# A change to a kernel

A Trainium2 kernel in raw Bass. Each change is traced through the code before it is run; then its result is given, and at the end why.

## The inputs

From the reference program:

~~~python
kernel_name = 'mk_early_fusion_embed_d1_tok_img768_r4_804004'
~~~

The reference program's inputs, by name, type and shape:

~~~text
x: float32 [64, 3, 64, 64]
x_txt: int32 [64, 77]
mask_BS_i1_0: int32 [64, 77]
pos_BS: int32 [64, 77]
mask_BS_i0_1: int32 [64, 77]
itok_BS_0_3: int32 [64, 77]
itok_BS_0_9: int32 [64, 77]
L0_tok_W: float32 [192, 768]
L0_tok_b: float32 [192]
L0_txt_W_word: float32 [30522, 192]
L0_txt_W_type: float32 [2, 192]
L0_txt_W_pos: float32 [128, 192]
L0_txt_W_match_ent: float32 [2, 192]
L0_txt_W_sf_ent: float32 [4, 192]
L0_txt_W_match_tok: float32 [2, 192]
L0_txt_W_sf_tok: float32 [4, 192]
L0_txt_W_etype: float32 [10, 192]
L0_txt_W_atype_ent: float32 [2, 192]
L0_txt_W_amatch: float32 [4, 192]
L0_txt_ln_gamma: float32 [192]
L0_txt_ln_beta: float32 [192]
L0_attn_w_qkv: float32 [192, 768]
L0_attn_temp: float32 [12, 1]
L0_attn_w_out: float32 [768, 192]
L0_attn_b_out: float32 [192]
L0_ffn_P: float32 [8, 192, 16]
L0_ffn_C: float32 [8, 64, 16]
L0_ffn_W1: float32 [8, 64, 16, 32]
L0_ffn_b1: float32 [8, 64, 32]
L0_ffn_W2: float32 [8, 64, 32, 16]
L0_ffn_b2: float32 [8, 64, 16]
L0_ffn_G1: float32 [128, 64]
L0_ffn_g1b: float32 [64]
L0_ffn_G2: float32 [64, 192]
L0_ffn_g2b: float32 [192]
~~~

## The kernel

This version passes the check below. Parts that the changes do not touch are left out, as marked.

~~~python
from contextlib import ExitStack
import numpy as np
import concourse.bass as bass
from concourse import mybir
from concourse.alu_op_type import AluOpType as ALU
ACT = mybir.ActivationFunctionType
AX = mybir.AxisListType
F32 = mybir.dt.float32
BF16 = mybir.dt.bfloat16
I32 = mybir.dt.int32
B = 64
NI, NT = 16, 77
N = NI + NT
TOK = B * N
D = 192
# ... lines 16 to 18 left out
JJ = 11
# ... lines 20 to 24 left out
CH = INNER // 128
UB = 4
UT = UB * N
ST = 124
SUB = UT // ST
UNITS = B // UB
S, R, M, H, G = 8, 16, 64, 32, 64
E = S * M
# ... lines 33 to 35 left out
EB, KH = M // 16, H // 8
PAIRS = S // 2
BLOCKS = 2 * EB
# ... lines 39 to 70 left out
def wait(eng, sem, value):
    if isinstance(value, int) and value <= 0:
        return
    eng.wait_ge(sem, value)
def dve_gated(tile, duo, piece=1):
    before = sum(d < duo for d in DVE_DUOS)
# ... lines 77 to 79 left out
    before = sum(1 if d in POOL_DUOS else 2 for d in range(duo))
# ... lines 81 to 100 left out
def build(nc, t):
    with ExitStack() as ctx:
        def sem(name):
            return ctx.enter_context(nc.semaphore(name))
        def sb(name, shape, dt=F32):
            return ctx.enter_context(nc.sbuf_tensor(name, shape, dt))
        h0 = nc.dram_tensor("h0_scratch", (TOK, D), F32, kind="Internal").ap()
        h1d = nc.dram_tensor("h1_scratch", (TOK, D), F32, kind="Internal").ap()
        zq = nc.dram_tensor("z_parts", (3, S * R, TOK), BF16, kind="Internal").ap()
        bq = nc.dram_tensor("bias_codes", (S * R, TOK), F32, kind="Internal").ap()
        gq = nc.dram_tensor("gates", (E, TOK), F32, kind="Internal").ap()
        rq = nc.dram_tensor("gate_scales", (S, TOK), F32, kind="Internal").ap()
        ident = sb("ident", [128, 128])
        w1s = sb("w1_stack", [ZROWS, E * H], BF16)
        w2p = sb("w2_pad", [128, S * 16, 32])
# ... lines 116 to 119 left out
        arena = sb("arena", [128, ARENA])
        class Carver:
            def __init__(self, start=0, end=ARENA):
                self.at, self.end = start, end
            def __call__(self, rows, shape, dt=F32):
                words = int(np.prod(shape)) * (2 if dt == BF16 else 4)
                words = -(-words // 4)
                ap = arena[0:rows, self.at:self.at + words]
# ... lines 128 to 146 left out
        w2f = cr(128, [EB, S, KH * R])
# ... lines 148 to 150 left out
        wpos = c1(128, [D])
        wsmall = c1(128, [D])
        rowidx = c1(SMALL, [1])
        iota_i = c1(128, [1], I32)
        iota_f = c1(128, [1])
        widx = c1(TT, [JJ * 4], I32)
        pos_ids = c1(128, [B * NT], I32)
        small_ids = c1(SMALL, [B * NT], I32)
        word_even = c1(TT, [2, 4, D])
        ohp = c1(128, [2, 4, TT])
        ohs = c1(128, [2, 4, TT])
        emb = c1(TT, [2, 4 * D])
        tst = c1(TT, [4, 6])
        tmv = c1(TT, [4, 2])
        tve = c1(TT, [4])
        trs = c1(TT, [4])
        tneg = c1(TT, [4])
        mhalf = c1(TT, [4])
        tgam = c1(TT, [D])
        tbet = c1(TT, [D])
        tout = c1(TT, [2, 4, D])
        img = c1(128, [2, D])
        b1f = c1(32, [EB, 128])
        b2f = c1(128, [PAIRS, R])
        cl = Carver(LATE)
        w1h = cl(128, [3, 2048], BF16)
        b1h = cl(32, [3, 512], BF16)
        wq = cl(DH2, [2, INNER])
        wout = cl(128, [CH, D])
        cl_weights_end = cl.at
        bout = cl(ST, [D])
        tempc = cl(128, [1])
        maskh = cl(128, [CH, HEADS])
        headsel = cl(128, [CH, 128])
        pz = cl(DH2, [2, 128])
        cbd = cl(128, [E])
        cw = Carver(cl.at)
        word_odd = cw(TT, [2, 4, D])
        c2 = Carver(0, LATE)
        wv = c2(128, [CH, UT])
        wsq = c2(128, [CH, UT])
        wpi = c2(128, [CH, UT])
        attended_end = c2.at
        st, mv, ve, nm, nb, rs, xn, xT = {}, {}, {}, {}, {}, {}, {}, {}
        def norm_tiles(k):
            st[k] = c2(ST, [SUB, 6])
            mv[k] = c2(ST, [SUB, 2])
            ve[k] = c2(ST, [SUB])
            nm[k] = c2(ST, [SUB])
            nb[k] = c2(ST, [SUB])
# ... lines 201 to 207 stand in the diff
        w2pi = c2(128, [CH, UT])
        n2 = c2(128, [CH, UB])
        n2m = c2(128, [CH, UB])
        inv = c2(128, [CH, UB])
        lsel = c2(128, [UB, CH, 32])
        lg = c2(128, [N])
        nmax = c2(128, [1])
        pe_ = c2(128, [N])
        psm = c2(128, [1])
        prc = c2(128, [1])
        pix = c2(128, [N + 1])
        pss = c2(128, [1])
        pse = c2(128, [1])
        rsc = c2(128, [CH, UB])
        dots = c2(128, [CH, UB])
        dsc = c2(128, [CH, UB])
        dmi = c2(128, [CH, UB])
        natt = c2(128, [CH, UB])
        attention_end = c2.at
        mh2 = c2(ST, [SUB])
        norm_tiles("G")
        h1 = c2(ST, [SUB, D])
        zf = c2(128, [UT])
        zr = c2(128, [UT])
        zh = c2(128, [3, UT], BF16)
        sc = c2(ST, [SUB, S, M + 8])
        v8 = c2(ST, [SUB, S, 8])
        v4 = c2(ST, [SUB, S, 8])
        mr = c2(ST, [SUB, S, M + 8])
        sd = c2(ST, [SUB, E])
        se = c2(ST, [SUB, E])
        gu = c2(ST, [SUB, E])
        vd = c2(ST, [SUB, S, 4])
        vx = c2(ST, [SUB, S, 4])
# ... lines 242 to 247 stand in the diff
        c3 = Carver()
        gst = c3(128, [2, PAIRS, TN])
        zst = c3(ZROWS, [2, PAIRS, TN], BF16)
        assert c3.at <= attended_end
        hid = c3(128, [2, 2, TN])
        code = c3(128, [TN])
        y1 = c3(G + 1, [TN])
        biased = c3(128, [TN])
        space0 = c3(128, [PAIRS, TN])
        assert c3.at <= attention_end
        bias_t = c3(128, [TN])
        scale_t = c3(128, [TN])
        h1t = c3(ST, [TSUB, D])
        outt = c3(ST, [2, TSUB, D])
        late_spaces = [c3(128, [PAIRS, TN]) for _ in range(SPACES - EARLY_SPACES)]
        assert c3.at <= LATE
        cg = Carver(ct.at, cl_weights_end)
        space1, space2 = cg(128, [PAIRS, TN]), cg(128, [PAIRS, TN])
        ce = Carver(cl.at)
        space3 = ce(128, [PAIRS, TN])
        spaces = [space0, space1, space2, space3] + late_spaces
        assert len(spaces) == SPACES
        s_w = sem("weights_loaded")
        s_w1f, s_w2f, s_b2f = sem("w1_raw_loaded"), sem("w2_raw_loaded"), sem("b2_raw_loaded")
        s_const = sem("pool_constants")
        s_cstd = sem("dve_constants")
        s_zero = sem("constants_zeroed")
        s_wc, s_ws = sem("w1_cast_to_part"), sem("w1_rest_taken")
        s_bc = sem("b2_placed")
        s_w2c = sem("w2_placed")
        s_stack = sem("w1_stack_written")
        s_xt = sem("patches_loaded")
        s_tf, s_tl, s_gb = sem("first_text_loaded"), sem("text_ids_loaded"), sem("gamma_beta_loaded")
        s_pad = sem("padding_zeroed")
        s_ix = sem("word_ids_loaded")
        s_tneg, s_xm = sem("means_negated"), sem("mean_taken_off")
        s_word = [sem(f"words_gathered{q}") for q in range(4)]
        s_oh, s_tps, s_emb, s_tst = sem("onehots_made"), sem("table_rows_summed"), sem("emb_summed"), sem("text_stats")
        s_tmv, s_tve, s_trs, s_tn = sem("text_moments"), sem("text_var_eps"), sem("text_rstd"), sem("text_normed")
        s_tmul, s_to = sem("text_scaled"), sem("text_ready")
        s_todma = [sem("text_stored0"), sem("text_stored1")]
        s_ips, s_iev = sem("image_summed"), sem("image_copied")
        s_idma = [sem("image_stored0"), sem("image_stored1")]
# ... lines 291 to 297 stand in the diff
        s_nb = {k: sem(f"mean_term_{k}") for k in "AG"}
        s_rs = {k: sem(f"rstd_{k}") for k in "AG"}
        s_nmean = {k: sem(f"mean_negated_{k}") for k in "AG"}
        s_xn = {k: sem(f"normed_{k}") for k in "AG"}
        s_tp = {k: sem(f"transposed_{k}") for k in "AG"}
        s_xt_ = {k: sem(f"xT_copied_{k}") for k in "AG"}
        s_wp = sem("w_product")
        s_wv, s_wsq = sem("w_copied"), sem("w_squared")
        s_nm, s_inv, s_L = sem("norms_floored"), sem("norms_inverted"), sem("head_weights")
        s_lg, s_lt, s_lm, s_pe = sem("logits"), sem("logits_tempered"), sem("logits_max"), sem("logits_exp")
        s_pr, s_pi, s_ps, s_pse, s_pix = (sem("pi_recip"), sem("pi_made"), sem("pi_sum"), sem("pi_sum_eps"),
                                          sem("pi_complete"))
        s_pb = sem("pi_spread")
        s_wpi, s_rsc = sem("w_pi"), sem("pi_scale_copied")
        s_w2pi = sem("w2_pi")
        s_dt, s_ds, s_dm, s_na = sem("dots_summed"), sem("dots_scaled"), sem("dots_negated"), sem("neg_attn")
        s_o, s_hp, s_h1, s_h1d = sem("attended"), sem("out_product"), sem("h1_ready"), sem("h1_stored")
        s_z, s_zf, s_z1, s_zr, s_z2, s_z3, s_zd = (sem("z_product"), sem("z_copied"), sem("z_part1"), sem("z_rest"),
                                                   sem("z_part2"), sem("z_part3"), sem("z_stored"))
        s_sp, s_sc, s_v8, s_v4, s_mr = (sem("scores"), sem("scores_copied"), sem("top8"), sem("top4"),
                                        sem("chosen_marked"))
        s_sd, s_se, s_gu, s_gs, s_gr = (sem("scores_shifted"), sem("scores_exp"), sem("gates_raw"),
                                        sem("top4_summed"), sem("gate_scales_made"))
        s_vd, s_vx = sem("top4_shifted"), sem("top4_exp")
        s_rp, s_rt, s_rd = sem("gate_scales_transposed"), sem("gate_scales_copied"), sem("gate_scales_stored")
        s_gt, s_gc, s_gd = sem("gates_transposed"), sem("gates_copied"), sem("gates_stored")
        s_gl = [sem(f"gates_loaded{q}") for q in range(2)]
        s_zl = [sem(f"codes_loaded{q}") for q in range(2)]
        s_ones = sem("one_rows_set")
        s_hp1, s_hid = sem("hidden_product"), sem("hidden_gelu")
        s_gat, s_pg = sem("hidden_gated"), sem("hidden_gated_by_pool")
        s_code = sem("chunk_decoded")
        s_f1, s_y1, s_f2, s_out = sem("g1_product"), sem("g1_gelu"), sem("g2_product"), sem("out_added")
        s_h1l, s_od = sem("h1_loaded"), [sem("out_stored0"), sem("out_stored1")]
        def wait_apart(eng, *waits):
            held = [(sm, v if isinstance(v, int) else eng.to_reg(v)) for sm, v in waits]
            if any(not isinstance(v, int) for _, v in held):
                eng.wait_ge(s_const, 1)
            for sm, v in held:
                wait(eng, sm, v)
        def duo_banks(duo):
            low = bank_of((duo, 0))
            assert duo not in WRAPS
            return ring[:, low:low + 2, 0:TN]
        def duo_bank(duo, k):
            return ring[:, bank_of((duo, k)), 0:TN]
        def gt_bank(s):
            return banks[s]
        def chunk(s, hb, k):
            return (s * KH + k) * EB + hb
        h0_b = h0.rearrange("(b n) d -> b n d", b=B)
        h0_u = h0.rearrange("(u s p) d -> u p s d", s=SUB, p=ST)
# ... lines 350 to 356 left out
        def units_first(ap, e):
            return ap.rearrange("p (e k m h) -> p e k h m", e=EB, k=KH, m=16)[:, e]
        def stacked(ap, e):
            return ap.rearrange("p (k h e m) -> p e k h m", e=EB, k=KH, m=16)[:, e]
        def word(jj):
            return (word_even, word_odd)[jj % 2][:, jj // 2 % 2]
        def normed(rows=TT):
            return ring[0:rows, 4:6, 0:2 * D]
# ... lines 365 to 376 left out
            eng.wait_ge(s_w2c, 1)
        def has(u):
            return not isinstance(u, int) or 0 <= u < UNITS
        def stage2_over(eng):
            eng.wait_ge(s_stack, 16 * 9)
            wait(eng, s_h1d, 16 * UNITS)
            wait(eng, s_zd, 48 * UNITS)
            wait(eng, s_gd, 16 * UNITS)
            wait(eng, s_bd, 16 * UNITS)
            wait(eng, s_rd, 16 * UNITS)
        block = ctx.enter_context(nc.Block())
        @block.sync
        def _(sp):
            sp.dma_start(widx, t["word_ids"]).then_inc(s_ix, 16)
            sp.dma_start(rowidx, t["row_index"]).then_inc(s_tf, 16)
            early, late = slice(0, EARLY), slice(EARLY, B * NT)
            sp.dma_start(small_ids[:, early], t["small_ids"][:, early]).then_inc(s_tf, 16)
            sp.dma_start(pos_ids[:, early], t["pos_ids"][0:1, early].to_broadcast([128, EARLY])).then_inc(s_tf, 16)
            sp.dma_start(wpos, t["w_pos"]).then_inc(s_tf, 16)
            sp.wait_ge(s_pad, 1)
            sp.dma_start(wsmall[0:SMALL], t["w_small"]).then_inc(s_tf, 16)
            sp.dma_start(tgam, t["gamma"][0:1, :].to_broadcast([TT, D])).then_inc(s_gb, 16)
            sp.dma_start(tbet, t["beta"][0:1, :].to_broadcast([TT, D])).then_inc(s_gb, 16)
            sp.dma_start(small_ids[:, late], t["small_ids"][:, late]).then_inc(s_tl, 16)
            sp.dma_start(pos_ids[:, late],
                         t["pos_ids"][0:1, late].to_broadcast([128, B * NT - EARLY])).then_inc(s_tl, 16)
            sp.dma_start(wtok, t["tok_w"].rearrange("(c p) e -> p c e", p=128)).then_inc(s_xt, 16)
            sp.dma_start(tokb[0:1], t["tok_b"]).then_inc(s_xt, 16)
            sp.dma_start(xt, t["x"].rearrange("(c p) n -> p c n", p=128)).then_inc(s_xt, 16)
            for s in range(S):
                sp.dma_start(b1f[KH * s:KH * s + KH],
                             t["b1"][16 * s:16 * s + 16].rearrange("(e k) x -> k e x", e=EB)).then_inc(s_w1f, 16)
            sp.dma_start(b2f, t["b2"]).then_inc(s_b2f, 16)
            sp.dma_start(g1w[:], t["g1"]).then_inc(s_w, 16)
            sp.dma_start(g1b[:], t["g1b"]).then_inc(s_w, 16)
            sp.dma_start(g2w[0:G], t["g2"]).then_inc(s_w, 16)
            sp.dma_start(g2w[G:G + 1], t["g2b"]).then_inc(s_w, 16)
            for h in range(2):
                sp.dma_start(wq[:, h], t["w_qkv"][DH2 * h:DH2 * h + DH2]).then_inc(s_w2l, 16)
            sp.dma_start(wout, t["w_out"].rearrange("(c p) e -> p c e", p=128)).then_inc(s_w2l, 16)
            sp.dma_start(bout, t["b_out"][0:1, :].to_broadcast([ST, D])).then_inc(s_w2l, 16)
            for h in range(2):
                sp.dma_start(pz[:, h], t["pz"][DH2 * h:DH2 * h + DH2]).then_inc(s_w2l, 16)
            sp.wait_ge(s_zero, 1)
            for b in range(UB):
                sp.dma_start(tempc[32 * b:32 * b + HEADS], t["temp"]).then_inc(s_w2l, 16)
            for s in range(S):
                sp.dma_start(cbd[R * s:R * s + R, M * s:M * s + M], t["ct"][R * s:R * s + R]).then_inc(s_w2l, 16)
            def store_text(jj, par):
                wait_apart(sp, (s_to, jj + 1))
# ... lines 427 to 448 stand in the diff
            def store_h1(u):
                wait_apart(sp, (s_h1, 2 * (u + 1)))
                sp.dma_start(h1_u[u], h1).then_inc(s_h1d, 16)
            def store_codes(u):
                wait_apart(sp, (s_z3, u + 1))
                for p in range(3):
                    sp.dma_start(zq[p, :, bass.ds(u * UT, UT)], zh[:, p]).then_inc(s_zd, 16)
            def store_gates(u):
                wait_apart(sp, (s_gc, SUB * (u + 1)))
                sp.dma_start(gq_w[:, :, bass.ds(u * UT, UT)], gh).then_inc(s_gd, 16)
            def store_bias(u):
                wait_apart(sp, (s_bt, u + 1))
                sp.dma_start(bq[:, bass.ds(u * UT, UT)], bt).then_inc(s_bd, 16)
            def store_scales(u):
                wait_apart(sp, (s_rt, u + 1))
# ... lines 464 to 471 stand in the diff
                if has(u3):
# ... lines 473 to 478 stand in the diff
                    load_xr(n1)
            pass_sp(-2)
            stage1_over(sp)
            for i in range(-1, UNITS + 1):
                pass_sp(i)
            def load_codes(tile, half):
                for i in range(6):
                    sp.dma_start(zst[R * i:R * i + R, half],
                                 zq_r[ZP[i], half, :, :, bass.ds(tile * TN, TN)]).then_inc(s_zl[half], 16)
            def load_gates(tile, o):
                for h in range(2):
                    sp.dma_start(gst[64 * h:64 * h + 64, o],
                                 gq_r[o, :, :, bass.ds(tile * TN, TN)]).then_inc(s_gl[o], 16)
            sp.wait_ge(s_h1, 2 * UNITS)
            sp.wait_ge(s_zd, 48 * (UNITS - 2))
            sp.wait_ge(s_gd, 16 * (UNITS - 3))
            load_codes(0, 0)
            load_gates(0, 0)
            pass_sp(UNITS + 1)
            load_codes(0, 1)
            load_gates(0, 1)
            pass_sp(UNITS + 2)
            pass_sp(UNITS + 3)
            pass_sp(UNITS + 4)
            stage2_over(sp)
            def load_bias(tile):
                wait_apart(sp, (s_cb, tile))
                sp.dma_start(bias_t, bq[:, bass.ds(tile * TN, TN)]).then_inc(s_bl, 16)
                sp.dma_start(scale_t, rq[:, bass.ds(tile * TN, TN)].unsqueeze(1).to_broadcast([S, R, TN])).then_inc(s_bl, 16)
            def load_h1(tile):
                wait_apart(sp, (s_out, TSUB // 2 * tile))
                sp.dma_start(h1t, h1_t[tile]).then_inc(s_h1l, 16)
            def store_out(tile, par):
                wait_apart(sp, (s_out, TSUB // 2 * (tile + 1)))
                sp.dma_start(out_t[tile], outt[:, par]).then_inc(s_od[par], 16)
            load_h1(0)
            load_bias(0)
            for par in range(2):
                sp.sem_inc(s_od[par], 16)
            def refill(tile, o):
                wait_apart(sp, (s_hp1, 2 * DUOS * (tile - 1) + DUOS * (o + 1)))
                load_codes(tile, o)
                last = DUOS // 2 * (o + 1) - 1
                wait_apart(sp, (s_gat, dve_gated(tile - 1, last)), (s_pg, pool_gated(tile - 1, last)))
                load_gates(tile, o)
            refill(1, 0)
            refill(1, 1)
            for i in range(0, (TILES - 2) // 2):
                for k in range(2):
                    tile = 2 * i + 1 + k
# ... lines 529 to 540 left out
        def _(pool):
# ... lines 542 to 578 left out
            for jj in range(2, JJ):
                text_rstd(jj)
                if jj + 4 < JJ:
# ... lines 582 to 586 left out
            def rstd(k, u, eps):
                wait_apart(pool, (s_mv[k], u + 1), (s_xn[k], u))
# ... lines 589 to 603 left out
            def shift(u, s):
                pool.wait_ge(s_v8, SUB * u + s + 1)
                wait(pool, s_se, SUB * (u - 1) + s + 1)
                p_.tensor_tensor(sd[:, s].rearrange("p (a b) -> p a b", a=S), sc[:, s, :, 0:M],
                                 v8[:, s, :, 0:1].to_broadcast([ST, S, M]), ALU.subtract).then_inc(s_sd, 1)
# ... lines 609 to 617 left out
            def residual_biased(u):
                pool.wait_ge(s_xr, 16 * (u + 1))
                wait(pool, s_h1, 2 * u)
                p_.tensor_tensor(xb, xr, bout.unsqueeze(1).to_broadcast([ST, SUB, D]), ALU.add).then_inc(s_xb, 1)
            def pass_pool(i):
                n2, u0, u1, u2 = i + 2, i, i - 1, i - 2
# ... lines 624 to 633 left out
                if has(n2):
                    rstd("A", n2, EPS_LN)
                if has(u0):
                    residual_biased(u0)
# ... lines 638 to 642 left out
                if has(n2):
                    mean_term("A", n2)
# ... lines 645 to 655 left out
            pool.wait_ge(s_w2l, 16 * (6 + UB + S))
# ... lines 657 to 660 left out
            pool.wait_ge(s_sd, SUB * UNITS)
            p_.memset(y1[G:G + 1], 1.0).then_inc(s_ones, 1)
            def gate_duo(tile, duo):
                quad, block, k, j = parts(duo)
                if duo == first_pool[block // EB]:
                    pool.wait_ge(s_gl[block // EB], 32 * (tile + 1))
                if tile == 0 and duo == min(d for d in POOL_DUOS if d >= FIRST_LATE):
                    stage2_over(pool)
                if first_of_quad(duo, POOL_DUOS):
                    wait(pool, s_code, QUADS * tile + quad - SPACES + 1)
                pool.wait_ge(s_hid, banks_gelu(tile, duo))
                p_.tensor_tensor(spaces[quad % SPACES][:, j:j + 2], hid[:, POOL_DUOS.index(duo) % 2],
                                 gst[:, block // EB, j:j + 2], ALU.mult).then_inc(s_pg, 1)
            def scale_code(tile):
                pool.wait_ge(s_ba, tile + 1)
                p_.tensor_tensor(code, biased, scale_t, ALU.mult).then_inc(s_cb, 1)
            first_pool = [min(d for d in POOL_DUOS if d >= DUOS // 2 * o) for o in range(2)]
            def pool_tile(tile, first):
                for duo in POOL_DUOS:
                    gate_duo(tile, duo)
                    if duo == BIAS_AFTER and not first:
                        scale_code(tile - 1)
            pool_tile(0, True)
            for tile in range(1, TILES):
                pool_tile(tile, False)
            scale_code(TILES - 1)
        @block.scalar
        def _(act):
            a_ = nc.scalar
            def image(k):
                act.wait_ge(s_ips, k + 1)
                wait(act, s_idma[k % 2], 16 * (k // 2))
                a_.copy(img[:, k % 2], banks[2 + k % 2][:, 0:D]).then_inc(s_iev, 1)
                act.wait_ge(s_iev, k + 1)
                act.dma_start(h0_b[8 * k:8 * k + 8, 0:NI, :], img[:, k % 2]).then_inc(s_idma[k % 2], 16)
            def mean_off(jj):
                act.wait_ge(s_tneg, jj + 1)
                wait(act, s_to, jj)
                for bb in range(4):
                    out = normed()[:, bb // 2, D * (bb % 2):D * (bb % 2) + D]
                    last = a_.activation(out, emb[:, jj % 2, D * bb:D * bb + D], ACT.Identity,
                                         bias=tneg[:, bb:bb + 1])
                last.then_inc(s_xm, 1)
            def b2_placed():
                for o in range(2):
                    rows = slice(64 * o, 64 * o + 64)
                    last = a_.copy(b2p[rows, :, 16 * o:16 * o + 16], b2f[rows])
                last.then_inc(s_bc, 1)
            def stack_part(i):
                act.dma_start(w1s[R * i:R * i + R].rearrange("r (s x) -> r s x", s=S),
# ... lines 711 to 718 stand in the diff
                if jj < 4:
                    image(2 * jj)
                    image(2 * jj + 1)
                if jj == 3:
                    act.wait_ge(s_ips, 8)
                    act.dma_start(w1f, t["w1"]).then_inc(s_w1f, 16)
                if jj == 7:
                    act.wait_ge(s_w1f, 16 * (S + 1))
                    for e in range(EB):
                        a_.copy(stacked(w1h[:, 0], e), units_first(w1f, e))
                    a_.copy(b1h[:, 0].rearrange("p (h x) -> p h x", h=8),
                            b1f.rearrange("p e (m h) -> p h (e m)", h=8)).then_inc(s_wc, 1)
                    act.wait_ge(s_b2f, 16)
                    act.wait_ge(s_zero, 1)
                    b2_placed()
                if jj == 10:
                    act.wait_ge(s_w2f, 16 * 2 * EB * EB)
                    w2v = w2f.rearrange("p g (j o) (k r) -> p g o j k r", o=2, r=R)
                    w2o = w2p[:].rearrange("p (j o k g) c -> p g o j k c", j=PAIRS, o=2, k=KH)
                    for g in range(EB):
                        for o in range(2):
                            last = a_.copy(w2o[:, g, o, :, :, 16 * o:16 * o + 16], w2v[:, g, o])
                    last.then_inc(s_w2c, 1)
                if jj == 9:
                    act.wait_ge(s_ws, 1)
                    a_.copy(w1h[:, 1], w1r)
                    a_.copy(b1h[:, 1], b1r).then_inc(s_wc, 1)
            stage1_over(act)
            def norm(k, u, src):
                act.wait_ge(s_rs[k], u + 1)
                act.wait_ge(s_nb[k], u + 1)
                wait(act, s_tp[k], u)
                for s in range(SUB):
                    last = a_.activation(xn[k][:, s], src[:, s], ACT.Identity, bias=nb[k][:, s:s + 1],
                                         scale=rs[k][:, s:s + 1])
                last.then_inc(s_xn[k], 1)
            def copy_xT(k, u):
                act.wait_ge(s_tp[k], u + 1)
                a_.copy(xT[k], ring[0:DH2, 4:6, 0:UT]).then_inc(s_xt_[k], 1)
            def w_copy(u, c):
                act.wait_ge(s_wp, CH * u + c + 1)
                wait(act, s_w2pi, CH * (u - 1) + c + 1)
                src = ring[:, c % 4, 0:UT]
                a_.copy(wv[:, c], src).then_inc(s_wv, 1)
                for b in range(UB):
                    last = a_.activation(wsq[:, c, N * b:N * b + N], src[:, N * b:N * b + N], ACT.Square,
                                         accum_out=n2[:, c, b:b + 1])
                last.then_inc(s_wsq, 1)
                if (u, c) in STACK_PARTS:
                    stack_part(STACK_PARTS[u, c])
# ... lines 769 to 775 left out
            def copy_scales(u):
                act.wait_ge(s_rp, u + 1)
                wait(act, s_rd, 16 * u)
                a_.copy(rt, banks[2][0:SUB * S, UT:UT + ST]).then_inc(s_rt, 1)
# ... lines 780 to 796 left out
            def logits_exp(u):
                act.wait_ge(s_lm, u + 1)
                a_.activation(pe_, lg, ACT.Exp, bias=nmax, accum_out=psm).then_inc(s_pe, 1)
            def scores_exp(u, s):
                act.wait_ge(s_sd, SUB * u + s + 1)
                wait(act, s_gu, SUB * (u - 1) + s + 1)
                a_.activation(se[:, s], sd[:, s], ACT.Exp).then_inc(s_se, 1)
            def top4_exp(u):
                act.wait_ge(s_vd, u + 1)
                wait(act, s_gs, u)
                a_.activation(vx, vd, ACT.Exp).then_inc(s_vx, 1)
                if u == UNITS - 1:
                    a_.activation(psm[0:1], psm[0:1], ACT.Gelu_apprx_tanh)
            def gates_copy(u, s):
                act.wait_ge(s_gt, SUB * u + s + 1)
                if s == 0:
                    if u == 0:
                        act.wait_ge(s_stack, 16 * 9)
                    wait(act, s_gd, 16 * u)
                    wait(act, s_bp, u)
                a_.copy(gh[:, :, ST * s:ST * s + ST],
                        gt_bank(s)[:, 0:4 * ST].rearrange("p (a b) -> p a b", a=4)).then_inc(s_gc, 1)
            def pass_act(i):
                n1, u0, u1, u2, u3, u4 = i + 1, i, i - 1, i - 2, i - 3, i - 4
                if has(u1):
                    w_copy(u1, 3)
                    w_copy(u1, 4)
                    w_copy(u1, 5)
                if has(u3):
                    z_copy(u3)
                    z_part1(u3)
                if has(u4):
                    top4_exp(u4)
                if has(u3):
                    scores_copy(u3, 0)
                    scores_copy(u3, 1)
                    z_part2(u3)
                    scores_exp(u3, 0)
                    scores_copy(u3, 2)
                if has(u1):
                    logits_exp(u1)
                if has(u4):
                    gates_copy(u4, 2)
                if has(u3):
                    scores_exp(u3, 1)
                    gates_copy(u3, 0)
                    gates_copy(u3, 1)
                if has(u4):
                    copy_bias(u4)
                if has(u2):
                    norm("G", u2, h1)
# ... lines 848 to 854 stand in the diff
                    copy_scales(u4)
                if has(u0):
                    w_copy(u0, 1)
                if has(u2):
                    copy_xT("G", u2)
                if has(u3):
                    scores_exp(u3, 2)
                if has(u0):
                    w_copy(u0, 2)
            for i in range(-1, UNITS + 4):
                pass_act(i)
            act.wait_ge(s_ones, 2)
            act.wait_ge(s_w, 64)
            def gelu(tile, duo):
                if duo in DVE_DUOS:
                    for k in range(2):
                        act.wait_ge(s_hp1, 2 * (DUOS * tile + duo) + k + 1)
                        product = duo_bank(duo, k)
                        a_.activation(product, product, ACT.Gelu_apprx_tanh).then_inc(s_hid, 1)
                    return
                act.wait_ge(s_hp1, 2 * (DUOS * tile + duo + 1))
                to_pool = hid[:, POOL_DUOS.index(duo) % 2]
                wait(act, s_pg, pool_gated(tile, duo) - 2)
                if duo in WRAPS:
                    for k in range(2):
                        product = duo_bank(duo, k)
                        last = a_.activation(to_pool[:, k], product, ACT.Gelu_apprx_tanh)
                    last.then_inc(s_hid, 1)
                else:
                    product = duo_banks(duo)
                    a_.activation(to_pool, product, ACT.Gelu_apprx_tanh).then_inc(s_hid, 1)
            def gelu_out(tile):
                act.wait_ge(s_f1, tile + 1)
                a_.activation(y1[0:G], ring[0:G, bank_of(("f1", 0)), 0:TN], ACT.Gelu_apprx_tanh,
                              bias=g1b[:]).then_inc(s_y1, 1)
            def tile_act(tile, first):
                for duo in range(DUOS):
                    gelu(tile, duo)
                    if not first:
                        if duo == OUT1_AT:
                            gelu_out(tile - 1)
            tile_act(0, True)
            for tile in range(1, TILES):
                tile_act(tile, False)
            gelu_out(TILES - 1)
        @block.vector
        def _(dve):
            v_ = nc.vector
            v_.memset(tokb, 0.0)
            v_.memset(wsmall, 0.0).then_inc(s_pad, 1)
            v_.memset(ohs, 0.0)
# ... lines 906 to 915 left out
            type_set(slice(0, EARLY))
# ... lines 917 to 942 left out
            def text_step(jj, par):
                old = not isinstance(jj, int) or jj > 0
                if not isinstance(jj, int) or 0 < jj < JJ - 1:
# ... lines 946 to 954 left out
                for bb in range(4):
                    last = v_.bn_stats(tst[:, bb], emb[:, par, D * bb:D * bb + D])
# ... lines 957 to 972 left out
            type_set(slice(EARLY, B * NT))
# ... lines 974 to 983 left out
            for e in range(EB):
# ... lines 985 to 999 left out
            dve.wait_ge(s_w2l, 16 * (6 + UB + S))
            def bn_stats(k, u, src):
                for s in range(SUB):
                    last = v_.bn_stats(st[k][:, s], src[:, s])
                last.then_inc(s_st[k], 1)
            def bn_aggr(k, u):
# ... lines 1006 to 1008 left out
                last.then_inc(s_mv[k], 1)
            def top8(u, s):
                n = SUB * u + s
                wait_apart(dve, (s_sc, n + 1), (s_sd, n - SUB + 1))
                for g in range(S):
# ... lines 1014 to 1018 left out
            def mark(u, s):
                wait_apart(dve, (s_v4, SUB * u + s + 1))
                for g in range(S):
                    last = v_.match_replace(mr[:, s, g], v4[:, s, g], sc[:, s, g], CHOSEN)
                last.then_inc(s_mr, 1)
            def raw(u, s):
# ... lines 1025 to 1028 left out
                v_.scalar_tensor_tensor(out=gu[:, s].rearrange("p (a b) -> p a b", a=S), in0=mr[:, s, :, 0:M],
                                        scalar=CHOSEN, in1=se[:, s].rearrange("p (a b) -> p a b", a=S),
                                        op0=ALU.is_equal, op1=ALU.mult).then_inc(s_gu, 1)
            def top4_shifted(u):
                dve.wait_ge(s_v8, SUB * (u + 1))
                wait(dve, s_vx, u)
                v_.tensor_tensor(vd, v8[:, :, :, 0:4], v8[:, :, :, 0:1].to_broadcast([ST, SUB, S, 4]),
# ... lines 1036 to 1058 left out
                wait(dve, s_pb, CH * u)
                v_.reciprocal(pix[:, N:N + 1], pse).then_inc(s_pix, 1)
            def w_pi(u, c):
                dve.wait_ge(s_pb, CH * u + (5 if c < 5 else 6))
                x = (N + 1) * (c % 5)
                pb = ring[:, 0:UB, x:x + N + 1]
                v_.tensor_tensor(wpi[:, c].rearrange("p (b n) -> p b n", b=UB),
                                 wv[:, c].rearrange("p (b n) -> p b n", b=UB), pb[:, :, 0:N],
                                 ALU.mult).then_inc(s_wpi, 1)
                v_.tensor_copy(rsc[:, c], pb[:, :, N]).then_inc(s_rsc, 1)
            def attn_dots(u, c):
                dve.wait_ge(s_w2pi, CH * u + c + 1)
                v_.tensor_reduce(dots[:, c], w2pi[:, c].rearrange("p (b n) -> p b n", b=UB), AX.X,
                                 ALU.add).then_inc(s_dt, 1)
            def dots_scaled(u):
                dve.wait_ge(s_dt, CH * (u + 1))
                dve.wait_ge(s_rsc, CH * (u + 1))
                v_.tensor_tensor(dsc, dots, rsc, ALU.mult).then_inc(s_ds, 1)
            def dots_negated(u):
                dve.wait_ge(s_ds, u + 1)
                v_.tensor_scalar(dmi, dsc, -1.0, -1.0, ALU.mult, ALU.add).then_inc(s_dm, 1)
            def neg_attn(u):
                dve.wait_ge(s_dm, u + 1)
                v_.reciprocal(natt, dmi).then_inc(s_na, 1)
            def norms_floored(u):
                dve.wait_ge(s_wsq, CH * (u + 1))
                v_.tensor_scalar(n2m, n2, 1e-24, None, ALU.max).then_inc(s_nm, 1)
            def norms_inverted(u):
                dve.wait_ge(s_nm, u + 1)
                v_.reciprocal(inv, n2m).then_inc(s_inv, 1)
            def head_weights(u):
                dve.wait_ge(s_inv, u + 1)
                v_.tensor_tensor(lsel[:, :, :, 0:HEADS], maskh.unsqueeze(1).to_broadcast([128, UB, CH, HEADS]),
                                 inv.rearrange("p c b -> p b c").unsqueeze(3).to_broadcast([128, UB, CH, HEADS]),
                                 ALU.mult).then_inc(s_L, 1)
            def logits_tempered(u):
                dve.wait_ge(s_lg, u + 1)
                v_.tensor_scalar(lg, banks[2][:, 0:N], tempc, None, ALU.mult).then_inc(s_lt, 1)
            def logits_max(u):
                dve.wait_ge(s_lt, u + 1)
                v_.tensor_reduce(nmax, lg, AX.X, ALU.max, negate=True).then_inc(s_lm, 1)
            def residual(u, half):
                dve.wait_ge(s_hp, 2 * u + half + 1)
                if half == 0:
                    dve.wait_ge(s_xb, u + 1)
                    wait(dve, s_h1d, 16 * u)
                    wait(dve, s_xn["G"], u)
                    v_.tensor_tensor(h1[:, 0:2], banks[3][0:ST, 0:2 * D].rearrange("p (a b) -> p a b", a=2),
                                     xb[:, 0:2], ALU.add).then_inc(s_h1, 1)
                else:
                    v_.tensor_tensor(h1[:, 2], banks[2][0:ST, 0:D], xb[:, 2], ALU.add).then_inc(s_h1, 1)
# ... lines 1110 to 1117 stand in the diff
            def pass_dve(i):
                n2, u0, u1, u2, u3 = i + 2, i, i - 1, i - 2, i - 3
                if has(u1):
                    dots_scaled(u1)
                if has(n2):
                    bn_stats_x0(n2)
                if has(u1):
                    dots_negated(u1)
                if has(u3):
                    top4(u3, 2)
                if has(u1):
                    neg_attn(u1)
                if has(u3):
                    mark(u3, 2)
                if has(u0):
                    norms_floored(u0)
                    norms_inverted(u0)
                if has(u3):
                    top4_shifted(u3)
                if has(u0):
                    head_weights(u0)
                if has(u3):
                    raw(u3, 2)
                    top4_summed(u3)
                if has(n2):
                    bn_aggr("A", n2)
                if has(u3):
                    scales_made(u3)
                if has(u2):
                    top8(u2, 0)
                if has(u0):
                    logits_tempered(u0)
                if has(u2):
                    top8(u2, 1)
                    top4(u2, 0)
                if has(u0):
                    logits_max(u0)
                if has(u2):
                    mark(u2, 0)
                if has(u0):
                    pi_recip(u0)
                if has(u2):
                    top4(u2, 1)
                if has(u0):
                    pi_made(u0)
                if has(u2):
                    raw(u2, 0)
                if has(u0):
                    pi_sum(u0)
                if has(u2):
# ... lines 1168 to 1199 left out
            def gate_duo(tile, duo):
                quad, block, k, j = parts(duo)
                if duo == first_dve[block // EB]:
                    dve.wait_ge(s_gl[block // EB], 32 * (tile + 1))
# ... lines 1204 to 1207 left out
                for p in range(2):
                    dve.wait_ge(s_hid, banks_gelu(tile, duo, p))
                    v_.tensor_tensor(spaces[quad % SPACES][:, j + p], duo_bank(duo, p),
                                     gst[:, block // EB, j + p], ALU.mult).then_inc(s_gat, 1)
# ... lines 1212 to 1246 left out
        def _(pe):
            t_ = nc.tensor
            def image(k):
# ... lines 1250 to 1253 left out
                t_.matmul(banks[2 + k % 2][:, 0:D], ones_row, tokb, start=False, stop=True).then_inc(s_ips, 1)
# ... lines 1255 to 1278 left out
            pe.wait_ge(s_w2l, 16 * (6 + UB + S))
            def transposes(k, u):
                pe.wait_ge(s_xn[k], u + 1)
                if k == "A":
                    wait(pe, s_gc, SUB * (u - 3) + 2)
                else:
                    pe.wait_ge(s_xt_["A"], min(u + 3, UNITS))
# ... lines 1286 to 1291 left out
            def w_product(u, c):
                if c == 0:
                    pe.wait_ge(s_xt_["A"], u + 1)
# ... lines 1295 to 1299 left out
                for h in range(2):
                    mm = t_.matmul(o, wq[:, h, 128 * c:128 * c + 128], xT["A"][:, h], start=(h == 0), stop=(h == 1))
# ... lines 1302 to 1308 left out
            def scales_transposed(u):
                pe.wait_ge(s_gr, u + 1)
                t_.transpose(banks[2][0:SUB * S, UT:UT + ST], gr.rearrange("p a b -> p (a b)"),
# ... lines 1312 to 1318 left out
            def scores(u, s):
# ... lines 1320 to 1323 left out
                for j in range(PAIRS):
                    rows = slice(32 * j, 32 * j + 32)
                    last = t_.matmul(ring[0:ST, j, 128 * s:128 * s + 128], zf[rows, ST * s:ST * s + ST],
                                     cbd[rows, 128 * j:128 * j + 128], start=True, stop=True)
# ... lines 1328 to 1339 left out
            def spread_pi(u, c):
# ... lines 1341 to 1347 left out
                for b in range(UB):
                    rows = slice(32 * b, 32 * b + 32)
                    last = t_.matmul(ring[:, b, x:x + N + 1], headsel[rows, c], pix[rows], start=True, stop=True)
# ... lines 1351 to 1375 left out
            def pass_pe(i):
# ... lines 1377 to 1393 left out
                if has(u0):
                    transposes("A", u0)
# ... lines 1396 to 1440 left out
            def hidden(tile, duo):
                quad, block, k, j = parts(duo)
                o, eb = divmod(block, EB)
# ... lines 1444 to 1453 left out
            def decode(tile, quad):
# ... lines 1455 to 1459 left out
                o, eb = divmod(block, EB)
# ... lines 1461 to 1503 left out
def kernel(**inputs):
# ... lines 1505 to 1514 left out
    rows = [a[n].shape[0] for n, _ in tables]
    arrays = {
# ... lines 1517 to 1521 left out
        "small_ids": np.concatenate([np.repeat(ids(i).reshape(1, -1), r, 0) for (_, i), r in zip(tables, rows)]),
        "row_index": np.concatenate([np.arange(r) for r in rows]).astype(np.float32).reshape(-1, 1),
# ... lines 1524 to 1536 left out
        "w2": a["L0_ffn_W2"].reshape(8, 4, 16, 4, 8, 16).transpose(2, 4, 0, 1, 3, 5).reshape(128, 2048),
# ... lines 1538 to 1553 left out
~~~

## The check

Each version is built for the chip and then run in the instruction-level simulator with its race detector on. The run must end, and the outputs must be finite and agree with the reference within bounds. A version can fail by a data race, a semaphore race, a deadlock, NaN or inf, wrong values, a read of memory that it has not written, or a refusal by the build. The simulator fills memory that was never written with NaN and refuses most reads of bytes that still belong to an earlier tile.

## Change 1, to the kernel above

~~~diff
--- before.py
+++ after.py
@@ -201,7 +201,6 @@
             rs[k] = c2(ST, [SUB])
             xn[k] = c2(ST, [SUB, D])
             xT[k] = c2(DH2, [2, UT])
-        x0 = c2(ST, [SUB, D])
         xr = c2(ST, [SUB, D])
         xb = c2(ST, [SUB, D])
         norm_tiles("A")
@@ -242,6 +241,7 @@
         gs = c2(ST, [SUB, S])
         gr = c2(ST, [SUB, S])
         rt = c2(SUB * S, [ST])
+        x0 = c2(ST, [2, SUB, D])
         ct = Carver(LATE, LATE + 3 * 1024 + 3 * 256)
         gh = ct(128, [4, UT])
         bt = ct(128, [UT])
@@ -291,7 +291,8 @@
         s_w2l = sem("attention_weights_loaded")
         s_c2 = sem("attention_constants")
         s_c2d = sem("attention_constants_dve")
-        s_x0, s_xr, s_xb = sem("x0_loaded"), sem("residual_loaded"), sem("residual_biased")
+        s_x0 = [sem(f"x0_loaded_{k}") for k in range(2)]
+        s_xr, s_xb = sem("residual_loaded"), sem("residual_biased")
         s_st = {k: sem(f"stats_{k}") for k in "AG"}
         s_mv = {k: sem(f"moments_{k}") for k in "AG"}
         s_ve = {k: sem(f"var_eps_{k}") for k in "AG"}
@@ -427,22 +428,12 @@
                 for bb in range(4):
                     dst = h0_b[16 * bb:16 * bb + 16, bass.ds(NI + 7 * jj, 7), :]
                     sp.dma_start(dst, tout[:, par, bb]).then_inc(s_todma[par], 16)
-            for jj in range(6):
+            for jj in range(JJ):
                 store_text(jj, jj % 2)
-            sp.wait_ge(s_ips, 8)
-            w2_from = t["w2"].rearrange("(m g a) (s e x) -> a e g m s x", m=16, a=2, s=S, e=EB)
-            for e in range(EB):
-                for a in range(2):
-                    for g in range(EB // 2):
-                        rows = slice(64 * a + 16 * e, 64 * a + 16 * e + 16)
-                        sp.dma_start(w2f[rows, 2 * g], w2_from[a, e, 2 * g]).then_inc(s_w2f, 16)
-                        sp.dma_start(w2f[rows, 2 * g + 1], w2_from[a, e, 2 * g + 1]).then_inc(s_w2f, 16)
-                store_text(6 + e, e % 2)
-            store_text(10, 0)
             stage1_stored(sp)
             def load_x0(u):
-                wait_apart(sp, (s_xn["A"], u))
-                sp.dma_start(x0, h0_u[u]).then_inc(s_x0, 16)
+                wait_apart(sp, (s_xn["A"], u - 1))
+                sp.dma_start(x0[:, u % 2], h0_u[u]).then_inc(s_x0[u % 2], 16)
             def load_xr(u):
                 wait_apart(sp, (s_xb, u))
                 sp.dma_start(xr, h0_u[u]).then_inc(s_xr, 16)
@@ -464,8 +455,6 @@
                 sp.dma_start(rq_u[u], rt).then_inc(s_rd, 16)
             def pass_sp(i):
                 n2, n1, u1, u2, u3, u4 = i + 2, i + 1, i - 1, i - 2, i - 3, i - 4
-                if has(n2):
-                    load_x0(n2)
                 if has(u4):
                     store_bias(u4)
                     store_scales(u4)
@@ -473,6 +462,8 @@
                     store_gates(u3)
                 if has(u2):
                     store_codes(u2)
+                if has(n2):
+                    load_x0(n2)
                 if has(u1):
                     store_h1(u1)
                 if has(n1):
@@ -711,8 +702,16 @@
                               w1h[:, WP[i]]).then_inc(s_stack, 16)
             def stack_bias(p):
                 act.dma_start(w1s[6 * R + p:6 * R + p + 1], b1h[:, p]).then_inc(s_stack, 16)
+            w2_from = t["w2"].rearrange("(m g a) (s e x) -> a e g m s x", m=16, a=2, s=S, e=EB)
+            def load_w2(e):
+                for a in range(2):
+                    for g in range(EB):
+                        rows = slice(64 * a + 16 * e, 64 * a + 16 * e + 16)
+                        act.dma_start(w2f[rows, g], w2_from[a, e, g]).then_inc(s_w2f, 16)
             for jj in range(JJ):
                 mean_off(jj)
+                if jj in (4, 5, 6, 8):
+                    load_w2((4, 5, 6, 8).index(jj))
                 if jj >= 8:
                     act.wait_ge(s_wc, 1)
                     stack_part((0, 3, 5)[jj - 8])
@@ -848,7 +847,7 @@
                 if has(u0):
                     copy_xT("A", u0)
                 if has(n1):
-                    norm("A", n1, x0)
+                    norm("A", n1, x0[:, n1 % 2])
                 if has(u0):
                     w_copy(u0, 0)
                 if has(u4):
@@ -1110,8 +1109,8 @@
                     if u == UNITS - 1:
                         v_.memset(zst[96:ZROWS], 1.0).then_inc(s_ones, 1)
             def bn_stats_x0(u):
-                dve.wait_ge(s_x0, 16 * (u + 1))
-                bn_stats("A", u, x0)
+                dve.wait_ge(s_x0[u % 2], 16 * (u // 2 + 1))
+                bn_stats("A", u, x0[:, u % 2])
             def bn_stats_h1(u):
                 dve.wait_ge(s_h1, 2 * (u + 1))
                 bn_stats("G", u, h1)
~~~

### Trace

1. Hunks in order.
   - `x0 = c2(ST, [SUB, D])` is removed from after `wpi`.
   - `x0 = c2(ST, [2, SUB, D])` is added after `rt`: 1152 words instead of 576.
   - `s_x0` becomes a list of two semaphores.
   - On SP, the w2 load and its `sp.wait_ge(s_ips, 8)` leave. `store_text` runs plainly over 11 steps.
   - `load_x0(u)` waits for `s_xn["A"]` at u - 1, fills half u % 2 and increments `s_x0[u % 2]`.
   - In `pass_sp`, `load_x0(n2)` moves from first place to after `store_bias`, `store_scales`, `store_gates` and `store_codes`.
   - On ACT, `load_w2(e)` is issued after `mean_off` at jj = 4, 5, 6, 8.
   - `norm("A", n1, ...)` and `bn_stats_x0` index the half by unit parity.

2. Are the halves reused safely? `load_x0(2)` overwrites half 0, last read by `norm("A", 0)`. It waits for `s_xn["A"]` at 1, which `last.then_inc(s_xn[k], 1)` of unit 0 gives. `load_x0(15)` waits for 14, so unit 13 is normed. Statistics of the old unit precede its norm through `s_rs`. Closed.

3. Are the semaphore values right? Unit 0 waits `s_x0[0]` at 16, unit 1 `s_x0[1]` at 16, unit 5 `s_x0[1]` at 48 (units 1, 3, 5), unit 15 at 128 (eight loads). The Trainium skill warns that two DMAs in flight on one semaphore can satisfy a wait early. Here the next load on a parity is issued only after the previous unit of that parity has been normed, so one load per semaphore is in flight.

4. The w2 loads. There are 2 × 4 per e over four e, 32 in all, giving 512. ACT waits `act.wait_ge(s_w2f, 16 * 2 * EB * EB)`; M = 64 gives EB = 4, so 512. The order is jj = 4, 5, 6, 8, all before jj = 10. The removed wait `s_ips >= 8` is met on ACT at jj == 3, where `act.wait_ge(s_ips, 8)` stands. The removed SP position also implied `s_to >= 6` before the first load, while `mean_off(4)` gives `s_to >= 4`. Whether w2f overlays anything live depends on the carver lines, which are left out. The operands are the same slices as before, on another queue that may issue DMAs.

5. The place of x0. `pass_sp(-2)` issues `load_x0(0)` before `stage1_over(sp)`, so half 0 is written after `stage1_stored(sp)` only. Whether the new offset lies over bytes that stage 1 still reads, such as w2f at jj == 10, depends on the left-out `cr` and `c1` starts. Growth is 2304 bytes per partition against LATE, whose value is left out. Both stay open.

6. The moved issue in `pass_sp`. SP is one program, and each `store_*` begins with a wait that blocks everything after it. At pass i the load of x0 for unit i + 2 now stands behind:
   - `store_gates(i-3)`: `wait_apart(sp, (s_gc, SUB * (u + 1)))`, that is `s_gc >= 3(i-2)`;
   - `store_codes(i-2)`: `s_z3 >= i-1`.
   Before, it stood ahead of both. Question: does either wait need work that comes after the statistics of unit i + 2?

7. First passes. i = -2, -1, 0 and 1 have no `u2` or `u3` in range, so units 0 to 3 load without these waits. At i = 2, `store_codes(0)` precedes `load_x0(4)`. z of unit 0 is copied in ACT pass 3 (`u3 = i - 3`), after `w_copy(2, 3..5)`. Who makes `s_z3`, and the `w_copy` suppliers on PE, lie partly in left-out lines, so this trip stays undecided.

8. i = 3. SP runs `store_gates(0)`, waiting `s_gc >= 3`, then `store_codes(1)`, then `load_x0(5)`. `s_gc` is incremented once per `gates_copy`. For unit 0, parts 0 and 1 come in ACT pass 3 (`has(u3)`), giving 2. Part 2 comes in ACT pass 4, under `if has(u4): gates_copy(u4, 2)`. That copy is the third increment, so SP needs ACT to reach it.

9. What stands before it in ACT pass 4? In order: `w_copy(3, 3..5)`, z and score copies of unit 1, `top4_exp(0)`, then `if has(u1): logits_exp(u1)` with u1 = 3, then `gates_copy(0, 2)`. `logits_exp(3)` begins `act.wait_ge(s_lm, u + 1)`, so `s_lm >= 4`. The increment comes from `logits_max(3)`.

10. Where is `logits_max(3)`? In `pass_dve`, `if has(u0): logits_max(u0)`, so DVE pass 3. Earlier in that pass stands `if has(n2): bn_stats_x0(n2)` with n2 = 5: `dve.wait_ge(s_x0[1], 16 * 3)`. The third increment of `s_x0[1]` comes only from `load_x0(5)`, which SP has not issued.

11. The ring is: DVE pass 3 waits for x0 of unit 5; SP stands in `store_gates(0)` waiting for `s_gc >= 3`; ACT pass 4 stands no later than `logits_exp(3)` waiting for `s_lm >= 4`; that needs DVE past `bn_stats_x0(5)`. `top4_exp(0)` in the same ACT pass closes a second ring: it waits for `s_vd`, from `top4_shifted(0)`, also in DVE pass 3 after the statistics. Can another instruction supply an increment? `s_lm`, `s_gc` and `s_x0[1]` have no other printed source.

12. Check that the old order escaped. There `load_x0(5)` came first in pass 3, behind pass 2's `store_codes(0)`, `store_h1(1)` and `load_xr(3)`. No `store_gates` had been issued in pass 2, since u3 = -1. The general trip had `store_gates(i-4)` ahead, needing ACT pass i and so `logits_max(i-1)` in DVE pass i - 1. That is already past. The move shifts the wait by one pass and closes the ring.

13. Weighing. The double buffer, semaphore counts and w2 total close. The stage 1 overlay and space stay unseen and could only produce a fault possibly met earlier. The ring at i = 3 is certain on every schedule, since each engine's program order fixes it. The forecast is a hang, no later than SP pass 3, with DVE waiting for unit 5's x0.

Verdict before the run: it deadlocks (chance of passing: 4 in 100).

### Result

The version failed with a data race.

~~~text
RaceCondition: Single-core race (core 0)
WRITE(arena) without proper synchronization with prior op READ(arena) which is DVE instruction #213, but this WRITE is only synchronized with DVE instructions through #212.
Prior Instruction I-7766 : DVE BNStatsAggregate wait:S[stats_A]>=1 out=[dt.float32@arena_set+7866:[[38840, 124], [1, 2]]] in=[dt.float32@arena_set+7848:[[38840, 124], [1, 6]]] 
Current Instruction I-7770 : DVE BNStats wait:S[x0_loaded_1]>=16 out=[dt.float32@arena_set+7848:[[38840, 124], [1, 6]]] in=[dt.float32@arena_set+25306:[[38840, 124], [1, 192]]] 
~~~

## Trying a fix

The message names two DVE instructions: the BNStats after `x0_loaded_1` >= 16 is unit 1, writing `st["A"]` at 7848; the prior BNStatsAggregate, #213, is unit 0, reading it. `load_x0(1)` formerly waited for `s_xn["A"]` >= 1, so arrived data also proved unit 0 normed. The changed line waits at u - 1, here 0, and DVE is known only through #212. The moments `mv["A"]`, read on Pool, lose the same protection, unless left-out waits of `bn_aggr` keep it. Waiting on `s_mv["A"]` would cover only the statistics; waiting for `s_xn["A"]` >= u before BNStats covers both and leaves the early load. Steps 8 to 11 also hold: `store_gates(0)` waits for `s_gc` >= 3, which needs DVE past the x0 of unit 5. The moved issue must therefore stand ahead of the stores again.

~~~diff
--- before.py
+++ after.py
@@ -456,4 +456,6 @@
             def pass_sp(i):
                 n2, n1, u1, u2, u3, u4 = i + 2, i + 1, i - 1, i - 2, i - 3, i - 4
+                if has(n2):
+                    load_x0(n2)
                 if has(u4):
                     store_bias(u4)
@@ -463,6 +465,4 @@
                 if has(u2):
                     store_codes(u2)
-                if has(n2):
-                    load_x0(n2)
                 if has(u1):
                     store_h1(u1)
@@ -1111,4 +1111,5 @@
             def bn_stats_x0(u):
                 dve.wait_ge(s_x0[u % 2], 16 * (u // 2 + 1))
+                wait(dve, s_xn["A"], u)
                 bn_stats("A", u, x0[:, u % 2])
             def bn_stats_h1(u):
~~~

The norm of unit u - 1 follows its rstd and mean term, which follow its aggregation, so the DVE wait orders both reused tiles. It asks for nothing that the old load did not ask for, and the load in first place removes the ring at pass 3. No count or space total changes. The remaining risk is a left-out overlay met in the final stage, or another ordering once carried by the old SP wait; neither looks likely. Chance of passing: 87 in 100.

The patched version passed the check.

The run confirms the two edits together; neither was tested alone, and the patched version was not run on a chip. It cures the race but adds more order than the message needs: unit u's statistics now wait for the norm of unit u - 1, so that overlap is given up, while the early load stays. The other edit puts `load_x0(n2)` back where it stood before the change, so that part of the change is taken back. "The moments `mv["A"]`, read on Pool, lose the same protection" guesses at left-out waits of `bn_aggr`. "must therefore stand ahead of the stores again": it need only stand ahead of `store_gates` and `store_codes`.

## Why change 1 failed

The message shows the rule: under this check a DVE write needs a wait or an explicit drain ordering it after an earlier DVE instruction's read of the same bytes. Before the change, `norm("A", u - 1)` waited for `s_rs["A"]`, whose producer `rstd` waits for `(s_mv[k], u + 1)`, the increment of `bn_aggr`; the x0 semaphore thus carried the statistics order too.

Chip harm is unclear. The Trainium skill calls VectorE's queue strict FIFO and measures a stale same-engine read after a write; this is a write after a read, and no run here shows what a chip does with it.

The trace in hindsight. Step 2 is true of the x0 halves, but it stopped there: "Statistics of the old unit precede its norm through `s_rs`. Closed." That protects an x0 half, but with u - 1 unit 0's norm need not precede unit 1's statistics. Only x0 was doubled; nobody asked what else the old wait protected. The printed `st[k] = c2(ST, [SUB, 6])` and `bn_stats_x0`, with `s_x0` as its only wait, show the gap.

Step 9 lists the score copies of unit 1 before `top4_exp(0)`, while `pass_act` issues `top4_exp` ahead of them; the ring does not depend on that order. Steps 8, 10 and 11 hold on the printed lines. The ring traced belongs to pass 3, and `store_codes(0)` already closes one in pass 2; the race of unit 1 comes before both; the hang itself was not run. The patched version lacks this ring, since it issues `load_x0(n2)` ahead of the stores. Step 13 ranked the hang first because the earlier race was missed; its "The double buffer, semaphore counts and w2 total close" is false of the double buffer, for the same reason as in step 2.

To carry over. When a load is prefetched one unit earlier by relaxing its wait, list every single-buffered tile that the old wait kept in order through the load's semaphore, here the statistics tile, and not only the buffer that was doubled.
